# A change to a kernel

A Trainium2 kernel in Tile. Each change is traced through the code before it is run; then its result is given, and at the end why.

## The inputs

From the reference program:

~~~python
kernel_name = 'mk_adj_preln_d2_adj_128_8f1b4a'
~~~

The reference program's inputs, by name, type and shape:

~~~text
x: float32 [16, 1024, 128]
adj: float32 [1024, 1024]
L0_gnn_weight: float32 [128, 128]
L0_gnn_bias: float32 [128]
L1_gnn_w3_w: float32 [128, 256]
L1_gnn_w3_b: float32 [128]
L1_gnn_u3_w: float32 [128, 128]
L1_gnn_u3_b: float32 [128]
L1_gnn_w4_w: float32 [128, 256]
L1_gnn_w4_b: float32 [128]
L1_gnn_w5_w: float32 [128, 256]
L1_gnn_w5_b: float32 [128]
L1_gnn_u5_w: float32 [128, 128]
L1_gnn_u5_b: float32 [128]
~~~

## The kernel

This version passes the check below.

~~~python
from contextlib import ExitStack
import concourse.bass as bass
import concourse.tile as tile
from concourse import mybir
from concourse._compat import with_exitstack
from concourse.masks import make_identity
F32 = mybir.dt.float32
AF = mybir.ActivationFunctionType
ALU = mybir.AluOpType
PSUM = bass.MemoryType.PSUM
P = 128
HALF = 512
BLK = 256
STEPS = 5
EPS = 1e-5
SQ = 32
NSQ = P // SQ
W3A, W3B, W4A, W4B, W5A, W5B, U3, U5, WG = range(9)
B3, B4, B5, BU3, BU5 = range(5)
EARLY = (
    ("=p3", "p3"),
    ("=p2", "p2"),
    ("a3", "q3", "+", "q4"),
    ("a9", "p3", "+", "a3"),
    ("a10", "p2", "-", "a3"),
    ("a1", "q1", "-", "q3"),
    ("a7", "p3", "-", "a1"),
    ("a2", "q1", "+", "q2"),
    ("a8", "p2", "+", "a2"),
    ("a4", "q1", "+", "q4"),
    ("=q4", "q4"),
    ("a13", "p4", "+", "a9"),
)
LATE = (
    ("a6 a5", "p23", "+", "q23"),
    ("a15", "p1", "+", "a8"),
    ("a18", "p4", "+", "a15"),
    ("a16", "a18", "-", "a2"),
    ("a17", "a16", "+", "a1"),
    ("=p1", "p1"),
    ("=p4", "p4"),
    ("a19", "q4", "+", "a18"),
    ("a14", "p1", "-", "a7"),
    ("a11", "q2", "+", "a3"),
    ("a12", "a13", "+", "a10"),
)
FORM = {a: i for i, a in enumerate(" ".join(f[0] for f in EARLY + LATE).split())}
PRODUCTS = (
    ("T", "=p3", 1, 0),
    ("U", "=p2", 1, 1),
    ("V", "a9", 2, 0),
    ("W", "a10", 2, 1),
    ("X", "a3", 3, 0),
    ("R", "a7", 1, 0),
    ("S", "a8", 1, 1),
    ("D1", "a4", 4, 0),
    ("D2", "=q4", 4, 0),
    ("O", "a13", 3, 0),
    ("Y", "a1", 1, 0),
    ("Z", "a2", 1, 1),
    ("M", "a5", 2, 0),
    ("N", "a6", 2, 1),
    ("J", "a16", 4, 0),
    ("K", "a17", 1, 0),
    ("L", "a18", 1, 1),
    ("A1", "=p1", 3, 0),
    ("A2", "=p4", 3, 0),
    ("F", "a19", 4, 0),
    ("H", "a14", 1, 0),
    ("I", "a15", 1, 1),
    ("E", "a11", 2, 0),
    ("G", "=q4", 2, 1),
    ("B", "a12", 1, 0),
    ("C", "=p4", 1, 1),
)
RIGHT = {p[0]: i for i, p in enumerate(PRODUCTS)}
OPENS = {"T": 1, "V": 2, "X": 3, "D1": 4, "J": 4, "F": 4}
RIGHT_SUMS = (
    ("N", "R24", "-", "R14"),
    ("Z", "R21", "-", "R24"),
    ("T", "R31", "-", "R34"),
    ("B", "R32", "+", "R33"),
    ("G", "R44", "-", "R34"),
    ("S", "N", "-", "R21"),
    ("t0", "R13", "+", "R14"),
    ("J", "R12", "+", "t0"),
    ("t1", "R23", "+", "R24"),
    ("K", "J", "-", "t1"),
    ("H", "t1", "-", "t0"),
    ("t2", "R31", "+", "R33"),
    ("R", "H", "-", "t2"),
    ("Y", "R", "-", "R12"),
    ("t3", "R12", "+", "R32"),
    ("M", "t3", "-", "R42"),
    ("t4", "K", "+", "B"),
    ("W", "t4", "-", "R22"),
    ("O", "R42", "-", "t4"),
    ("U", "W", "+", "R21"),
    ("X", "W", "m", "R34"),
    ("V", "O", "-", "R34"),
    ("A2", "R41", "-", "O"),
    ("F", "O", "+", "R43"),
    ("L", "t1", "-", "F"),
    ("I", "R14", "-", "L"),
    ("t5", "t1", "-", "R44"),
    ("C", "R43", "-", "t5"),
    ("t6", "R11", "+", "S"),
    ("D1", "t6", "-", "R"),
    ("D2", "A2", "-", "D1"),
)
SINGLES = (("A1", 0, 0), ("E", 1, 1))
ANY, BLOCK, HOLD = range(3)
FREE = (7, 10, 17, 24)
PLAIN = ((0, 0), (1, 1), (0, 1), (1, 0))
UNITS = ((1, 0), (1, 1), (0, 0), (0, 1))
@with_exitstack
def tile_two_gnn_layers(
    ctx: ExitStack,
    tc: tile.TileContext,
    x: bass.AP,
    adjT: bass.AP,
    weights: bass.AP,
    biases: bass.AP,
    gbias: bass.AP,
    out: bass.AP,
):
    nc = tc.nc
    pin = tc.keep_in_program_order
    B, N, D = x.shape
    NC = N // P
    NH = N // HALF
    CH = HALF // P
    NB = N // BLK
    SB = BLK // P
    pairs = B // 2
    const = ctx.enter_context(tc.tile_pool(name="const", bufs=1))
    pre = ctx.enter_context(tc.tile_pool(name="pre", bufs=4))
    nat = ctx.enter_context(tc.tile_pool(name="nat", bufs=4))
    flip = ctx.enter_context(tc.tile_pool(name="flip", bufs=2))
    tr = ctx.enter_context(tc.tile_pool(name="tr", bufs=6))
    agg = ctx.enter_context(tc.tile_pool(name="agg", bufs=1))
    work = ctx.enter_context(tc.tile_pool(name="work", bufs=4))
    small = ctx.enter_context(tc.tile_pool(name="small", bufs=2))
    dram = ctx.enter_context(tc.tile_pool(name="dram", bufs=1, space=bass.MemoryType.DRAM))
    ps_m = ctx.enter_context(tc.tile_pool(name="ps_m", bufs=1, space=PSUM))
    ps_g = ctx.enter_context(tc.tile_pool(name="ps_g", bufs=4, space=PSUM))
    def dma(out, in_):
        pin(nc.sync.dma_start(out=out, in_=in_))
    def by_slots(ap):
        return ap.rearrange("(p c) d -> p c d", c=NC)
    def load_x(b, parts=1):
        xt = pre.tile([P, NC, D], F32, tag="xt", name=f"xt_{b}")
        for k in range(parts):
            cs = bass.ts(k, NC // parts)
            dma(xt[:, cs], by_slots(x[b])[:, cs])
        return xt
    right_op = const.tile([P, len(PRODUCTS), SB, BLK], F32, tag="right", name="right_op")
    forms = const.tile([P, len(FORM), SB, D], F32, tag="forms", name="forms")
    raw = [[None] * NH for _ in range(NB)]
    def load_adj(i, g):
        if g == 0:
            t = nat.tile([P, N], F32, tag="hN", name=f"raw_{i}")
        else:
            first = len(FORM) - (NB - i) * 2 * SB
            t = forms[:, first : first + 2 * SB].rearrange("p s j d -> p (s j d)")
        raw[i][g] = t.rearrange("p (c n) -> p c n", c=SB)
        dma(raw[i][g], adjT[:, bass.ts(i, SB), bass.ts(g, HALF)])
    xts = {0: load_x(0, 2)}
    load_adj(0, 0)
    xts[1] = load_x(1)
    for g in range(NH):
        for i in range(NB):
            if (i, g) != (0, 0):
                load_adj(i, g)
    for b in range(2, 4):
        xts[b] = load_x(b)
    for name, i, j in SINGLES:
        dma(right_op[:, RIGHT[name]], adjT[:, bass.ts(i, SB), bass.ts(j, BLK)])
    gb = const.tile([P, D], F32, tag="gb", name="gb")
    dma(gb, gbias.to_broadcast([P, D]))
    w_sb = const.tile([P, 9, D], F32, tag="w", name="w_sb")
    dma(w_sb, weights)
    b_sb = const.tile([P, 5], F32, tag="b", name="b_sb")
    dma(b_sb, biases)
    mhalf = const.tile([P, NC], F32, tag="mhalf", name="mhalf")
    pin(nc.gpsimd.memset(mhalf, -0.5))
    ident = const.tile([P, P], F32, tag="ident", name="ident")
    make_identity(nc, ident)
    between = {}
    def adj_sums(first, last):
        def operand(name):
            if name in RIGHT:
                return right_op[:, RIGHT[name]]
            if name in between:
                return between[name]
            i, j = int(name[1]) - 1, int(name[2]) - 1
            return raw[i][j // 2][:, :, bass.ts(j % 2, BLK)]
        for dst, a, op, b in RIGHT_SUMS[first:last]:
            if dst not in RIGHT:
                tag = "rz"[len(between) % 2]
                t = work.tile([P, HALF], F32, tag=tag, name=f"between_{dst}")
                between[dst] = t.rearrange("p (c n) -> p c n", c=SB)
            o = operand(dst)
            if op == "+":
                pin(nc.vector.tensor_add(o, operand(a), operand(b)))
            elif op == "-":
                pin(nc.vector.tensor_sub(o, operand(a), operand(b)))
            else:
                pin(
                    nc.vector.scalar_tensor_tensor(
                        o, operand(a), -1.0, operand(b), ALU.mult, ALU.subtract
                    )
                )
    bsum = const.tile([P, 3], F32, tag="bsum", name="bsum")
    def weight_sums():
        for wa, wb in ((W3A, W3B), (W4A, W4B), (W5A, W5B)):
            pin(nc.vector.tensor_add(w_sb[:, wa, :], w_sb[:, wa, :], w_sb[:, wb, :]))
        pin(nc.vector.tensor_sub(w_sb[:, W3A, :], w_sb[:, W3A, :], w_sb[:, W4A, :]))
        for i, (ba, bb) in enumerate(((B3, BU3), (B4, BU3), (B5, BU5))):
            pin(nc.vector.tensor_add(bsum[:, i : i + 1], b_sb[:, ba : ba + 1], b_sb[:, bb : bb + 1]))
    def normalize(dst, src, nm, then, in_halves=False):
        stats, mv, ve, rstd, nmr = {}, {}, {}, {}, {}
        every, first, second = range(NC), range(CH), range(CH, NC)
        def statistics(i, cs):
            if i not in stats:
                stats[i] = small.tile([P, NC, 6], F32, tag="stats", name=f"stats_{nm}{i}")
            for c in cs:
                pin(nc.vector.bn_stats(stats[i][:, c, :], src[i][:, c, :]))
        def scales(i, cs=every):
            if i not in mv:
                mv[i] = small.tile([P, NC, 2], F32, tag="mv", name=f"mv_{nm}{i}")
                ve[i] = small.tile([P, NC], F32, tag="ve", name=f"ve_{nm}{i}")
                rstd[i] = small.tile([P, NC], F32, tag="rstd", name=f"rstd_{nm}{i}")
                nmr[i] = small.tile([P, NC], F32, tag="nmr", name=f"nmr_{nm}{i}")
            for c in cs:
                pin(nc.vector.bn_aggr(mv[i][:, c, :], stats[i][:, c, :]))
            part = slice(cs[0], cs[-1] + 1)
            pin(nc.vector.tensor_scalar_add(ve[i][:, part], mv[i][:, part, 1], EPS))
            pin(nc.gpsimd.tensor_tensor(rstd[i][:, part], ve[i][:, part], mhalf[:, part], ALU.pow))
        def shift(i, cs=every):
            part = slice(cs[0], cs[-1] + 1)
            pin(
                nc.vector.scalar_tensor_tensor(
                    nmr[i][:, part], mv[i][:, part, 0], -1.0, rstd[i][:, part], ALU.mult, ALU.mult
                )
            )
        def relu(i, cs=every):
            for c in cs:
                pin(
                    nc.scalar.activation(
                        dst[i][:, :, c, :],
                        src[i][:, c, :].rearrange("p (a e) -> p a e", e=SQ),
                        AF.Relu,
                        bias=nmr[i][:, c : c + 1],
                        scale=rstd[i][:, c : c + 1],
                    )
                )
        yield ANY
        if in_halves:
            for cs in (first, second):
                statistics(0, cs)
                scales(0, cs)
            shift(0, first)
            relu(0, first)
            statistics(1, first)
            shift(0, second)
            relu(0, second)
            statistics(1, second)
            scales(1)
            shift(1)
            relu(1)
            then(0)
            then(1)
            return
        statistics(0, first)
        yield ANY
        statistics(0, second)
        yield ANY
        scales(0)
        yield ANY
        statistics(1, first)
        yield ANY
        shift(0)
        relu(0, first)
        statistics(1, second)
        yield ANY
        relu(0, second)
        then(0)
        scales(1)
        yield ANY
        shift(1)
        relu(1, first)
        yield ANY
        relu(1, second)
        then(1)
    def make_forms(hN, which):
        def operand(name):
            names = name.split()
            if names[0] in FORM:
                f = forms[:, FORM[names[0]] : FORM[names[0]] + len(names)]
                return f.rearrange("p i s (a e) -> p a (i s) e", e=SQ)
            h, first, last = hN["pq".index(name[0])], int(name[1]), int(name[-1])
            return h[:, :, (first - 1) * SB : last * SB, :]
        def piece(form):
            def run():
                o = operand(form[0])
                if len(form) == 2:
                    pin(nc.scalar.copy(o, operand(form[1])))
                elif form[2] == "+":
                    pin(nc.vector.tensor_add(o, operand(form[1]), operand(form[3])))
                else:
                    pin(nc.vector.tensor_sub(o, operand(form[1]), operand(form[3])))
            return run
        return [piece(f) for f in which]
    def aggregate(hN, nm, place, spare=False):
        banks = {}
        late = make_forms(hN, LATE)
        def halves(bank):
            return banks[bank].rearrange("p (h n) -> p h n", h=2)
        def multiply(k):
            name, form, bank, half = PRODUCTS[k]
            opens = OPENS.get(name)
            if opens:
                if spare and opens < 3:
                    banks[bank] = ps_g.tile([P, HALF], F32, tag="pg", name=f"b{name}_{nm}")
                else:
                    banks[bank] = ps_m.tile([P, HALF], F32, tag=f"b{bank}", name=f"b{name}_{nm}")
            for c in range(SB):
                pin(
                    nc.tensor.matmul(
                        halves(bank)[:, half],
                        forms[:, FORM[form], c, :],
                        right_op[:, RIGHT[name], c, :],
                        start=bool(opens) and c == 0,
                        stop=c == SB - 1,
                        skip_group_check=True,
                    )
                )
        def pair_of(bank, name):
            t = agg.tile([P, 2, BLK], F32, tag="tap", name=f"{name}_{nm}", bufs=4)
            pin(nc.scalar.copy(t, halves(bank)))
            return t
        def one_of(bank, name):
            t = agg.tile([P, BLK], F32, tag=name, name=f"{name}_{nm}")
            pin(nc.scalar.copy(t, halves(bank)[:, 0]))
            return t
        def scratch(name):
            return agg.tile([P, BLK], F32, tag=name, name=f"{name}_{nm}")
        def add(o, a, b):
            pin(nc.vector.tensor_add(o, a, b))
        def sub(o, a, b):
            pin(nc.vector.tensor_sub(o, a, b))
        def both(t):
            return t.unsqueeze(1).to_broadcast([P, 2, BLK])
        mT, m, v = [], {}, {}
        def blocks(i):
            return mT[i].rearrange("p (j n) -> p j n", j=NB)
        def outputs():
            for i in range(2):
                mT.append(agg.tile([P, N], F32, tag="mT", name=f"mT_{nm}_{i}", bufs=2))
                for j in range(NB):
                    m["PQ"[i] + str(j + 1)] = blocks(i)[:, j]
                m["PQ"[i]] = mT[i].rearrange("p (g h n) -> p g h n", g=2, h=2)[:, :, 1, :]
        def follow(n):
            if n == 2:
                v["tu"] = pair_of(1, "tu")
            elif n == 4:
                v["vw"] = pair_of(2, "vw")
            elif n == 5:
                v["x"] = one_of(3, "x")
            elif n == 6:
                outputs()
                v["c"] = scratch("c")
                add(v["c"], v["vw"][:, 0], v["vw"][:, 1])
            elif n == 7:
                v["rs"] = pair_of(1, "rs")
                add(m["P1"], v["tu"][:, 0], v["tu"][:, 1])
                sub(m["P1"], m["P1"], v["c"])
            elif n == 10:
                v["g"] = one_of(3, "g")
            elif n == 11:
                sub(m["Q1"], halves(4)[:, 0], v["rs"][:, 0])
                sub(m["Q1"], m["Q1"], v["rs"][:, 1])
            elif n == 12:
                v["yz"] = pair_of(1, "yz")
                v["o"] = scratch("o")
                sub(v["o"], v["g"], v["c"])
            elif n == 14:
                v["mn"] = pair_of(2, "mn")
                add(m["Q"], v["yz"], both(v["x"]))
            elif n == 15:
                v["j"] = one_of(4, "j")
            elif n == 16:
                v["f"] = scratch("f")
                add(v["f"], v["mn"][:, 0], v["mn"][:, 1])
                sub(v["f"], v["f"], v["x"])
            elif n == 17:
                v["kl"] = pair_of(1, "kl")
                add(m["Q1"], m["Q1"], v["f"])
                sub(m["P3"], v["j"], v["o"])
            elif n == 19:
                add(m["Q3"], v["kl"][:, 0], v["kl"][:, 1])
                sub(m["Q3"], m["Q3"], v["j"])
            elif n == 20:
                sub(m["Q3"], m["Q3"], v["f"])
                add(m["P1"], halves(3)[:, 0], m["P1"])
            elif n == 22:
                v["hi"] = pair_of(1, "hi")
                add(m["Q3"], halves(4)[:, 0], m["Q3"])
            elif n == 24:
                sub(m["P3"], m["P3"], v["hi"][:, 0])
                sub(m["P3"], m["P3"], v["hi"][:, 1])
            elif n == 25:
                sub(m["Q"], halves(2), m["Q"])
            elif n == 26:
                add(m["P"], halves(1), both(v["o"]))
        for k in range(len(PRODUCTS)):
            multiply(k)
            follow(k + 1)
            if k < len(late):
                late[k]()
            place(k + 1)
        return mT
    def aggregate_plainly(hN, nm, place):
        mT = [agg.tile([P, N], F32, tag="mT", name=f"mT_{nm}_{i}", bufs=2) for i in range(2)]
        k = 0
        for g in range(NH):
            for i in range(2):
                bank = ps_g.tile([P, HALF], F32, tag="pg", name=f"pq_{nm}_{i}_{g}")
                for c in range(NC):
                    pin(
                        nc.tensor.matmul(
                            bank,
                            hN[i][:, c, :],
                            raw[c // SB][g][:, c % SB],
                            start=c == 0,
                            stop=c == NC - 1,
                        )
                    )
                    if c == CH - 1:
                        k += 1
                        place(k)
                pin(nc.scalar.copy(mT[i][:, bass.ts(g, HALF)], bank))
                k += 1
                place(k)
        return mT
    def scratch_for(kind, nm):
        scratch = dram.tile([P, N], F32, tag=f"{kind}_{nm}", name=f"{kind}_{nm}")
        return scratch, scratch.rearrange("(a y) (k f) -> k y a f", a=NSQ, k=NSQ)
    def by_blocks(hN, k):
        return hN[bass.ts(k, SQ)].rearrange("y a j e -> y a (j e)")
    def natural_tile(nm, tag="hN"):
        return nat.tile([P, NSQ, NC, SQ], F32, tag=tag, name=f"{tag}_{nm}")
    def squares_of_half(sq, g):
        return sq[:, :, bass.ts(g, CH), :].rearrange("p k j e -> p j k e")
    def transposed_half(hT, g):
        return hT[:, bass.ts(g, HALF)].rearrange("p (j k e) -> p j k e", j=CH, k=NSQ)
    def natural_from(hT, nm):
        stored = {}
        for i in (1, 0):
            sq = flip.tile([P, NSQ, NC, SQ], F32, tag="sq", name=f"sq_{nm}_{i}")
            for g in range(NH):
                pin(nc.vector.transpose(squares_of_half(sq, g), transposed_half(hT[i], g)))
            scratch, stored[i] = scratch_for("fn", f"{nm}_{i}")
            dma(scratch, sq.rearrange("p k j e -> p (k j e)"))
        hN = {}
        for i in (1, 0):
            hN[i] = natural_tile(f"{nm}_{i}")
            for k in range(NSQ):
                dma(by_blocks(hN[i], k), stored[i][k])
        return [hN[0], hN[1]]
    def transposed_from(scratch, nm):
        sq = flip.tile([P, NSQ, NC, SQ], F32, tag="sq", name=f"sqt_{nm}")
        dma(sq.rearrange("p k j e -> p (k j e)"), scratch)
        hT = tr.tile([P, N], F32, tag="hT", name=f"hT_{nm}")
        def squares(g):
            return lambda: pin(nc.vector.transpose(transposed_half(hT, g), squares_of_half(sq, g)))
        return hT, [squares(g) for g in range(NH)]
    parked = {}
    x1s = {}
    begun = set()
    fixed = {}
    todo = []
    background = {"gen": None, "kind": None}
    def proceed():
        background["kind"] = next(background["gen"], None)
    def put(k, *pieces):
        fixed.setdefault(k, []).extend(pieces)
    def place(k):
        for piece in fixed.pop(k, ()):
            piece()
        if k in FREE or k in ("r1", "r3", "z2"):
            if todo and k in (10, 17, 24, "z2"):
                todo.pop(0)()
            elif background["kind"] == ANY:
                proceed()
    def prelude(pair, kept=None):
        both = (2 * pair, 2 * pair + 1)
        for b in both:
            if b not in xts:
                xts[b] = load_x(b)
        xt = [xts.pop(b) for b in both]
        yield ANY
        yield ANY
        while pair % 2 == 0 and pair > 2 and pair - 2 not in begun:
            yield HOLD
        h0 = [natural_tile(f"a{b}", "hP") for b in both]
        if kept is not None:
            slots = [h.rearrange("p a j e -> p (a j e)").rearrange("p (j d) -> p j d", d=D) for h in h0]
            h0 = [s.rearrange("p j (a e) -> p a j e", e=SQ) for s in slots]
        def add_bias(i):
            for c in range(NC):
                pin(nc.gpsimd.tensor_add(xt[i][:, c, :], xt[i][:, c, :], gb))
        yield from normalize(h0, xt, f"a{pair}", add_bias, in_halves=pair == 0)
        background["h"] = h0
        yield BLOCK
        if kept is not None:
            aT = aggregate_plainly(slots, f"a{pair}", place)
        else:
            aT = aggregate(h0, f"a{pair}", background["place"], spare=True)
        for i, g in PLAIN:
            yield ANY
            pt = ps_g.tile([P, CH, D], F32, tag="pg", name=f"po_{both[i]}_{g}")
            for j in range(CH):
                pin(
                    nc.tensor.matmul(
                        pt[:, j, :],
                        aT[i][:, bass.ts(g * CH + j, P)],
                        w_sb[:, WG, :],
                        start=True,
                        stop=True,
                    )
                )
            half = xt[i][:, bass.ts(g, CH), :]
            pin(nc.vector.tensor_add(half, pt, half))
        for i, b in enumerate(both):
            x1s[b] = dram.tile([P, NC, D], F32, tag=f"x1d_{b}", name=f"x1d_{b}")
        hN = [natural_tile(f"b{b}", "hP") for b in both]
        parked[pair] = []
        def park(i):
            scratch, blocks = scratch_for("ft", f"{both[i]}")
            for k in range(NSQ):
                dma(blocks[k], by_blocks(hN[i], k))
            dma(x1s[both[i]], xt[i])
            parked[pair].append((scratch, blocks))
        yield from normalize(hN, xt, f"b{pair}", park)
        if kept is not None:
            kept[pair] = hN
    def preludes(first):
        for pair in range(first, pairs):
            yield from prelude(pair)
    def gates(mT, hT, nm):
        def view(t, u):
            return t[u[0]][:, bass.ts(u[1], HALF)]
        def add(bank, w, moving, start, stop):
            pin(
                nc.tensor.matmul(
                    bank, w_sb[:, w, :], moving, start=start, stop=stop, skip_group_check=True
                )
            )
        banks, rh, z = {}, {}, {}
        for k, u in enumerate(UNITS):
            tag = f"{nm}_{u[0]}{u[1]}"
            pg = ps_g.tile([P, HALF], F32, tag="pg", name=f"pr_{tag}")
            add(pg, W4A, view(mT, u), True, False)
            add(pg, U3, view(hT, u), False, True)
            r = work.tile([P, HALF], F32, tag="r", name=f"r_{tag}")
            pin(nc.scalar.activation(r, pg, AF.Sigmoid, bias=bsum[:, 1:2]))
            pin(nc.vector.tensor_mul(r, r, view(hT, u)))
            banks[u], rh[u] = pg, r
            place(f"r{k}")
        for k, u in enumerate(UNITS):
            add(banks[u], W3A, view(mT, u), False, True)
            t = work.tile([P, HALF], F32, tag="z", name=f"z_{nm}_{u[0]}{u[1]}")
            pin(nc.scalar.activation(t, banks[u], AF.Sigmoid, bias=bsum[:, 0:1]))
            z[u] = t
            place(f"z{k}")
        for u in UNITS:
            tag = f"{nm}_{u[0]}{u[1]}"
            pg = ps_g.tile([P, HALF], F32, tag="pg", name=f"pv_{tag}")
            add(pg, W5A, view(mT, u), True, False)
            add(pg, U5, rh[u], False, True)
            hv = work.tile([P, HALF], F32, tag="hv", name=f"hv_{tag}", bufs=3)
            pin(nc.scalar.activation(hv, pg, AF.Tanh, bias=bsum[:, 2:3]))
            h = view(hT, u)
            pin(nc.vector.tensor_sub(hv, hv, h))
            pin(nc.vector.tensor_mul(hv, hv, z[u]))
            pin(nc.vector.tensor_add(h, h, hv))
    state = {}
    def begin(i, pair, hN):
        state[i] = {"pair": pair, "step": 0, "hN": hN}
    def transposes(i, pair):
        both = {k: transposed_from(parked[pair][k][0], f"{2 * pair + k}") for k in (1, 0)}
        state[i]["next hT"] = [both[k][0] for k in range(2)]
        return both[1][1] + both[0][1]
    GATE_PLACES = ("r0", "r0", "r0", "r1", "r2", "r3", "z0", "z0", "z1", "z2", "z2", "z3")
    def step(i):
        st = state[i]
        pair, n = st["pair"], st["step"]
        nm = f"{pair}_{n}"
        if n == 0:
            st["hT"] = st.pop("next hT")
        hT = st["hT"]
        last = n == STEPS - 1
        final = last and pair == pairs - 1
        follower = pair + 2
        new = None
        if last and follower < pairs:
            for k, piece in zip(("r0", "r1", "r2", "r3"), transposes(i, follower)):
                put(k, piece)
            new = [natural_tile(f"{follower}_{k}", "hP") for k in range(2)]
            for k in (1, 0):
                for q in range(NSQ):
                    dma(by_blocks(new[k], q), parked[follower][k][1][q])
        if final:
            st["x1"] = [load_x1(2 * pair + k) for k in range(2)]
        mT = aggregate(st["hN"], nm, place)
        begun.add(pair)
        if background["kind"] == HOLD:
            proceed()
        other = state[1 - i]
        block = background["kind"] == BLOCK
        following = background["h"] if block else other["hN"] if other["pair"] is not None else None
        if following is not None:
            for k, piece in zip(GATE_PLACES, make_forms(following, EARLY)):
                put(k, piece)
        gates(mT, hT, nm)
        if final:
            finish(pair, hT)
            st["pair"] = None
            return
        for piece in fixed.pop("layout", ()):
            piece()
        hN = natural_from(hT, nm)
        st["step"] += 1
        st["hN"] = hN
        if last:
            for k in range(2):
                todo.extend(output(2 * pair + k, hN[k]))
            if new is not None:
                nxt = st["next hT"]
                begin(i, follower, new)
                state[i]["next hT"] = nxt
            else:
                st["pair"] = None
        if block:
            ops = dict(zip(range(14, 26), make_forms(other["hN"], EARLY)))
            background["place"] = lambda k: ops[k]() if k in ops else None
            proceed()
            for k in range(1, 5):
                put(k, proceed)
    def load_x1(b):
        x1 = pre.tile([P, NC, D], F32, tag="xt", name=f"x1_{b}")
        dma(x1, x1s[b])
        return x1
    def finish(pair, hT):
        x1 = state[pair % 2]["x1"]
        banks = {}
        for k, (i, g) in enumerate(UNITS):
            banks[i, g] = ps_m.tile([P, CH, D], F32, tag=f"b{k + 1}", name=f"pf_{i}_{g}")
            half = x1[i][:, bass.ts(g, CH), :]
            pin(
                nc.tensor.matmul(
                    banks[i, g], ident, half, start=True, stop=False, skip_group_check=True
                )
            )
        for i, g in UNITS:
            for j in range(CH):
                pin(
                    nc.tensor.matmul(
                        banks[i, g][:, j, :],
                        hT[i][:, bass.ts(g * CH + j, P)],
                        ident,
                        start=False,
                        stop=True,
                        skip_group_check=True,
                    )
                )
            half = x1[i][:, bass.ts(g, CH), :]
            pin(nc.scalar.copy(half, banks[i, g]))
            dma(by_slots(out[2 * pair + i])[:, bass.ts(g, CH)], half)
    def output(b, h):
        x1 = load_x1(b)
        def piece(g):
            def run():
                js = bass.ts(g, CH)
                part = x1[:, js, :].rearrange("p j (a e) -> p a j e", e=SQ)
                pin(nc.vector.tensor_add(part, part, h[:, :, js, :]))
                if g == NH - 1:
                    dma(by_slots(out[b]), x1)
            return run
        return [piece(g) for g in range(NH)]
    kept = {}
    one, two = prelude(0, kept), prelude(1, kept)
    def run(gen, n=1):
        for _ in range(n):
            next(gen, None)
    def later(gen, n=1):
        return lambda: run(gen, n)
    run(one, 4)
    put(1, lambda: adj_sums(0, 5))
    put(2, lambda: adj_sums(5, 10))
    put(3, lambda: adj_sums(10, 15))
    put(4, later(two, 5))
    put(5, later(two, 2))
    put(6, later(two, 2))
    put(7, later(two, 2), lambda: adj_sums(15, 19))
    put(8, lambda: adj_sums(19, 23))
    run(one)
    def begin_first():
        begin(0, 0, kept[0])
        early = make_forms(kept[0], EARLY)
        for piece in early[:4]:
            piece()
        put(7, *early[4:8])
        put(8, *early[8:])
        squares = transposes(0, 0)
        put(4, squares[0], squares[1])
        put(5, squares[2], squares[3])
    put(1, later(one, 4))
    put(2, later(one, 2))
    put(3, later(one, 2))
    put(4, later(one, 2), lambda: adj_sums(23, 27))
    put(5, later(one, 2), lambda: adj_sums(27, len(RIGHT_SUMS)))
    put(6, begin_first)
    run(two)
    weight_sums()
    def begin_second():
        begin(1, 1, kept[1])
        put("layout", *transposes(1, 1))
        background["gen"] = preludes(2)
        proceed()
    for k in range(1, 5):
        put(k, later(two))
    for k in range(6, 22, 2):
        put(k, later(two))
    put(22, begin_second)
    state[1] = {"pair": None}
    step(0)
    step(1)
    while any(st["pair"] is not None for st in state.values()):
        for i in range(2):
            if state[i]["pair"] is not None:
                step(i)
    for piece in todo:
        piece()
def kernel(**inputs):
    import numpy as np
    import concourse.bacc as bacc
    from concourse.bass_utils import run_bass_kernel_spmd
    def at(name):
        return np.asarray(inputs[name])
    B, N, D = at("x").shape
    nch = N // P
    adj = at("adj").reshape(P, nch, P, nch)
    mats = []
    for name in ("L1_gnn_w3_w", "L1_gnn_w4_w", "L1_gnn_w5_w"):
        w = at(name)
        mats += [w[:, :D].T, w[:, D:].T]
    mats += [at("L1_gnn_u3_w").T, at("L1_gnn_u5_w").T, at("L0_gnn_weight")]
    cols = [at(f"L1_gnn_{n}_b") for n in ("w3", "w4", "w5", "u3", "u5")]
    laid = {
        "x": at("x"),
        "adjT": adj.transpose(2, 3, 1, 0).reshape(P, nch, N),
        "weights": np.stack(mats, axis=1),
        "biases": np.stack(cols, axis=1),
        "gbias": at("L0_gnn_bias").reshape(1, D),
    }
    nc = bacc.Bacc("TRN2", target_bir_lowering=False, num_devices=1)
    arrays, args = {}, []
    for name, a in laid.items():
        a = np.ascontiguousarray(a)
        arrays[f"in_{name}_dram"] = a
        args.append(nc.dram_tensor(f"in_{name}_dram", a.shape, mybir.dt.from_np(a.dtype), kind="ExternalInput").ap())
    args.append(nc.dram_tensor("out_0_dram", (B, N, D), F32, kind="ExternalOutput").ap())
    with tile.TileContext(nc) as tc:
        tile_two_gnn_layers(tc, *args)
    r = run_bass_kernel_spmd(nc, [arrays], core_ids=[0])
    return r.results[0]["out_0_dram"]
~~~

## The check

Each version is built for the chip and then run in the instruction-level simulator with its race detector on. The run must end, and the outputs must be finite and agree with the reference within bounds. A version can fail by a data race, a semaphore race, a deadlock, NaN or inf, wrong values, a read of memory that it has not written, or a refusal by the build. The simulator fills memory that was never written with NaN and refuses most reads of bytes that still belong to an earlier tile. Tile gives a tile its slot at its first write; tiles of one tag take their slots in the order in which the code first writes them, while other ready work may be reordered; a deadlock over slots is found when the kernel is built. The race detector takes semaphore waits and drains, with what follows from them, as order. Queue order serves between TensorE's matmuls and transposes, except in the row-tile case below; on another engine it does not order a compute instruction's write after an earlier compute instruction's read, whatever the distance. It also counts as data races, when nothing orders them, two engines on one PSUM bank and 32-partition quadrant, reads included; two matmuls from different row tiles of one tiling mode into one bank and quadrant; and two Pool instructions in which different Q7 cores both read or both write the same 16 partitions, the cores being counted from each operand's start partition. A wait on an engine's compute instruction covers its earlier compute instructions. Most reads of SBUF or PSUM bytes last written under another tensor's name are refused, padding included.

## Change 1, to the kernel above

~~~diff
--- before.py
+++ after.py
@@ -164,7 +164,10 @@
             first = len(FORM) - (NB - i) * 2 * SB
             t = forms[:, first : first + 2 * SB].rearrange("p s j d -> p (s j d)")
         raw[i][g] = t.rearrange("p (c n) -> p c n", c=SB)
-        dma(raw[i][g], adjT[:, bass.ts(i, SB), bass.ts(g, HALF)])
+        parts = SB if (i, g) == (0, 0) else 1
+        for k in range(parts):
+            cs = bass.ts(k, SB // parts)
+            dma(raw[i][g][:, cs], adjT[:, bass.ts(i, SB), bass.ts(g, HALF)][:, cs])
     xts = {0: load_x(0, 2)}
     load_adj(0, 0)
     xts[1] = load_x(1)
@@ -269,8 +272,6 @@
             scales(1)
             shift(1)
             relu(1)
-            then(0)
-            then(1)
             return
         statistics(0, first)
         yield ANY
@@ -285,8 +286,8 @@
         statistics(1, second)
         yield ANY
         relu(0, second)
+        scales(1)
         then(0)
-        scales(1)
         yield ANY
         shift(1)
         relu(1, first)
@@ -340,8 +341,8 @@
             t = agg.tile([P, 2, BLK], F32, tag="tap", name=f"{name}_{nm}", bufs=4)
             pin(nc.scalar.copy(t, halves(bank)))
             return t
-        def one_of(bank, name):
-            t = agg.tile([P, BLK], F32, tag=name, name=f"{name}_{nm}")
+        def one_of(bank, name, tag=None):
+            t = agg.tile([P, BLK], F32, tag=tag or name, name=f"{name}_{nm}")
             pin(nc.scalar.copy(t, halves(bank)[:, 0]))
             return t
         def scratch(name):
@@ -378,8 +379,10 @@
                 sub(m["P1"], m["P1"], v["c"])
             elif n == 10:
                 v["g"] = one_of(3, "g")
+            elif n == 9:
+                v["d"] = one_of(4, "d", "j")
             elif n == 11:
-                sub(m["Q1"], halves(4)[:, 0], v["rs"][:, 0])
+                sub(m["Q1"], v["d"], v["rs"][:, 0])
                 sub(m["Q1"], m["Q1"], v["rs"][:, 1])
             elif n == 12:
                 v["yz"] = pair_of(1, "yz")
@@ -477,6 +480,7 @@
             return lambda: pin(nc.vector.transpose(transposed_half(hT, g), squares_of_half(sq, g)))
         return hT, [squares(g) for g in range(NH)]
     parked = {}
+    bias_of = {}
     x1s = {}
     begun = set()
     fixed = {}
@@ -511,7 +515,10 @@
         def add_bias(i):
             for c in range(NC):
                 pin(nc.gpsimd.tensor_add(xt[i][:, c, :], xt[i][:, c, :], gb))
-        yield from normalize(h0, xt, f"a{pair}", add_bias, in_halves=pair == 0)
+        if kept is not None:
+            bias_of[pair] = lambda: [add_bias(i) for i in range(2)]
+        then = add_bias if kept is None else lambda i: None
+        yield from normalize(h0, xt, f"a{pair}", then, in_halves=pair == 0)
         background["h"] = h0
         yield BLOCK
         if kept is not None:
@@ -629,6 +636,8 @@
             finish(pair, hT)
             st["pair"] = None
             return
+        if last and not final:
+            st["x1"] = [load_x1(2 * pair + k) for k in range(2)]
         for piece in fixed.pop("layout", ()):
             piece()
         hN = natural_from(hT, nm)
@@ -636,7 +645,7 @@
         st["hN"] = hN
         if last:
             for k in range(2):
-                todo.extend(output(2 * pair + k, hN[k]))
+                todo.extend(output(2 * pair + k, st["x1"][k], hN[k]))
             if new is not None:
                 nxt = st["next hT"]
                 begin(i, follower, new)
@@ -679,8 +688,7 @@
             half = x1[i][:, bass.ts(g, CH), :]
             pin(nc.scalar.copy(half, banks[i, g]))
             dma(by_slots(out[2 * pair + i])[:, bass.ts(g, CH)], half)
-    def output(b, h):
-        x1 = load_x1(b)
+    def output(b, x1, h):
         def piece(g):
             def run():
                 js = bass.ts(g, CH)
@@ -703,9 +711,9 @@
     put(3, lambda: adj_sums(10, 15))
     put(4, later(two, 5))
     put(5, later(two, 2))
-    put(6, later(two, 2))
+    put(6, later(two, 2), lambda: bias_of[0]())
     put(7, later(two, 2), lambda: adj_sums(15, 19))
-    put(8, lambda: adj_sums(19, 23))
+    put(8, lambda: adj_sums(19, 23), lambda: bias_of[1]())
     run(one)
     def begin_first():
         begin(0, 0, kept[0])
~~~

### Trace

1. Hunks in order.
 - `load_adj`: the DMA for (0,0) becomes two DMAs over dim c of `raw[0][0]` (tag hN); the others keep one.
 - `normalize`, halves branch: `then(0)`, `then(1)` go.
 - `normalize`, ordinary branch: `scales(1)` now stands before `then(0)` (tags mv, ve, rstd, nmr of `small`, bufs=2).
 - `one_of` takes an optional tag.
 - `follow`: n == 9 copies bank 4 half 0 to `v["d"]` under tag "j" of `agg` (bufs=1); n == 11 reads that SBUF tile.
 - `bias_of` is a new dict; for `kept` pairs (0, 1) `then` does nothing and the bias is deferred.
 - `step`: x1 loads (tag xt, bufs=4) move ahead of `natural_from`; `output` receives them.
 - `put(6)` and `put(8)` of the first plain aggregation run the two deferred biases.

2. Adjacency load. The constants imply N = 1024 if NB = 4 (names R11 to R44), so NC=8, SB=2, CH=4, NH=2. For (0,0) `parts` = 2: k=0 gives cs 0:1, k=1 gives cs 1:2. Destination `raw[0][0][:, cs]` is [128,1,512], and the source `adjT[:, 0:2, 0:512][:, cs]` is the same shape. Together they cover c = 0 and 1, that is all 1024 columns of the tile. For the others cs = 0:2, the whole. Destinations are disjoint in SBUF and partitions stay in dim 0, as the Trainium skill's SBUF page asks. Is a reader able to see only one part landed? Readers `raw[c // SB][g][:, c % SB]` are tracked per access by Tile, which emits a wait for whichever DMA wrote the bytes. Closed.

3. Bias of pair 0. Who reads `xt` with the bias? `nc.vector.tensor_add(half, pt, half)` in the PLAIN loop, after `aggregate_plainly`. Does the bias come before that? `aggregate_plainly` calls `place` twice for each of four (g,i): k = 1..8. `put(6, ..., lambda: bias_of[0]())` fires in the third bank's second place. The generator `one` then reaches the first `yield ANY` of the PLAIN loop; the adds come only in the following `later(one, 4)`. Is it too early? The readers of raw xt are `bn_stats` and `relu`, all traced by `run(one, 4)`: nexts 1 and 2 give the two plain yields, 3 gives normalize's first yield, 4 runs the halves branch whole and stops at `yield BLOCK`. The bias follows them. The in-place write after ScalarE reads is a cross-engine dependency that Tile fills with a wait. Closed.

4. Bias of pair 1. Does `bias_of[1]` exist at place 8, and are the reads of xt traced by then? It is set during next 3 of `two`. Nexts: place 4 gives 5, place 5 gives 2 (7), place 6 gives 2 (9), place 7 gives 2 (11). Yields of `two`: two plain ones; in normalize, start (3), statistics first (4), statistics second (5), scales (6), statistics(1, first) (7), shift/relu first (8), relu second plus `scales(1)` (9), relu(1, first) (10); then next 11 runs `relu(1, second)`, the no-op `then(1)`, and stops at BLOCK. Place 8 therefore adds after every raw read. The `run(two)` that resumes it comes later, and its PLAIN adds later still. Each bias is added once: `then` is a lambda returning None for kept pairs, and pairs from 2 still get `add_bias`. Python closure: `xt` and `add_bias` belong to each generator frame, so pairs do not mix. Closed.

5. GpSimd legality of the deferred adds: `xt[i][:, c, :]` with `gb`, all SBUF, all 128 partitions from partition 0. Every core reads and writes its own 16 partitions, so no cross-core overlap arises. `gb` is loaded by DMA earlier in the trace.

6. `scales(1)` before `then(0)`. Does it read unwritten stats? `bn_aggr(mv[1][:, c], stats[1][:, c])` for c 0..7 needs both halves; `statistics(1, first)` and `statistics(1, second)` are traced in earlier segments. Tag order: no `yield` lies between `scales(1)` and `then(0)`, and neither `add_bias` nor `park` touches `small`. First writes per tag keep their order, so no slot cycle appears. For `park`, DMA reads of hN[0] and xt[0] are independent of mv/rstd of index 1. On Pool, the pow now precedes 8 bias adds on other buffers. Closed.

7. `v["d"]`. Which product is ninth? T,U,V,W,X,R,S,D1,D2: the ninth is D2. D1 opens bank 4 with start at c=0; D2 accumulates without start into the same half. So at n=9 half 0 is complete, and J, the next user, is the fifteenth. No product in 10 and 11 (O, Y) touches bank 4, so the value equals what n=11 formerly read. The `elif n == 9` standing behind `n == 10` has no effect. Operands of `sub(m["Q1"], v["d"], v["rs"][:, 0])` are [128,256] fp32 SBUF, legal on VectorE.

8. Tag "j", one slot. Could d and j wait on each other? Per aggregate: d is written at n=9 and last read by the first sub at n=11; j is written at n=15 and last read at n=19. In the next aggregate, d waits for the n=19 read. Each wait points to an instruction earlier in pinned order. Shapes match, so the slot is equally large. No later line reads `v["d"]`, so no read of the slot as j occurs. Closed.

9. Bank 4 collision: the ScalarE copy at n=9 comes before J's opening under a new `ps_m` tile of tag b4, bufs=1. That tile waits for the old one's release, which depends on the copy. Products 10 to 14 write banks 3, 1, 1, 2, 2. No same-bank pair remains unordered.

10. Moved x1 loads. `if last and not final` stands after the `final` return, so `st["x1"]` is set whenever `todo.extend(output(..., st["x1"][k], ...))` runs. `begin` replaces `state[i]`, but `st` still names the old dict, and the use comes before it anyway. Contents: `x1s[b]` was written in `park` of its own prelude, long before step 4.

11. Can the moved load block the SP queue? It waits for a slot of tag xt, 4 buffers. Between the new and old positions lie the "layout" pieces (`transposes(1, 1)`: sq and hT) and `natural_from` (sq, dram, hN). None of them accesses a `pre` tile, so every accessor of the slot's earlier owner that preceded the load before still precedes it. The order of first writes in tag xt is also the same: k=0 then k=1, and the block `proceed()` comes after. All waits point backward in the pinned order; no cycle. `todo` pieces popped at later places belong to tiles whose order against the loads has not changed. Closed.

12. Weighing: no step leaves an open fault. Space does not grow, since d shares tag "j". The riskiest new access is the deferred in-place bias of pair 1, closed by the 5+2+2+2 = 11 nexts that bring `two` to `yield BLOCK` before place 8. Next is the shared slot "j", closed by d's last read at n == 11 ahead of j's write at n == 15. The forecast is a pass.

Verdict before the run: it passes the check (chance of passing: 95 in 100).

### Result

The version passed the check. It also gave the right result on a Trainium2 chip.

## Why change 1 passed

A near version deadlocked:

~~~text
DeadlockException: Deadlock detected!
Tile x1_3_3409 (needed by I-3410, InstDMACopy from kernel.py::148) is waiting for a slot of tag 'xt' of pool 'pre' (bufs=4); all of that tag's slots are held by x1_1_3165, x1_2_3407, xt_8_2849, xt_9_2851.
Tile j_2_0_3591 (needed by I-3592, InstTensorCopy from kernel.py::346) is waiting for a slot of tag 'j' of pool 'agg' (bufs=1); all of that tag's slots are held by d_2_0_3561.
Tile bF_2_0_3612 (needed by I-3613, InstMatmult from kernel.py::331) is waiting for a slot of tag 'b4' of pool 'ps_m' (bufs=1); all of that tag's slots are held by bJ_2_0_3588.
[cut]
~~~

From that version to this one:

~~~diff
--- before.py
+++ after.py
@@ -624,6 +624,4 @@
         mT = aggregate(st["hN"], nm, place)
         begun.add(pair)
-        if last and not final:
-            st["x1"] = [load_x1(2 * pair + k) for k in range(2)]
         if background["kind"] == HOLD:
             proceed()
@@ -639,4 +637,6 @@
             st["pair"] = None
             return
+        if last and not final:
+            st["x1"] = [load_x1(2 * pair + k) for k in range(2)]
         for piece in fixed.pop("layout", ()):
             piece()
~~~

The place most at risk is the early load of x1 for an output, because tag `xt` has four slots. When pair 0 ends, `todo` receives four pieces: two for x1_0, two for x1_1. The next step is the last of pair 1. Its `place` calls pop at 10, 17, 24 and "z2", so the fourth piece, the last add on x1_1 and `dma(by_slots(out[b]), x1)`, is traced inside `gates`.

In this version `st["x1"] = [load_x1(2 * pair + k) for k in range(2)]` stands after `gates(mT, hT, nm)` and the `final` return. All four pieces therefore precede the loads of x1_2 and x1_3.

The near version loads right after `aggregate`, when only three pieces have been traced. x1_0 is finished after 17, so x1_2 gets its slot. x1_3 needs another, but the message shows x1_1, x1_2, xt_8 and xt_9 holding all four. x1_1 can be freed only by the "z2" piece, which the code pins behind the waiting load. The lines on `j` and `b4` belong to pair 2's step 0 and are likely consequences: their holders wait on work behind the stuck load.

The rules come from the code (`bufs=4`, `pin`, the pops) and the message. The kernel before the change was protected by loading inside `output`, after `natural_from`.

The trace in hindsight. The forecast was right. Step 11 decided it: from the old load position to the new one it found only the "layout" pieces and `natural_from`, none touching a `pre` tile, so the accessors of earlier `xt` owners keep their place. It did not name the pop at "z2", the nearest edge of that argument, and step 12 ranked the deferred bias and the shared slot "j" as the riskiest instead. Recounted: 5+2+2+2 = 11 nexts, banks 3, 1, 1, 2, 2 for products 10 to 14, D2 ninth, J fifteenth, last read of j at n == 19. All hold. The result settles the slot doubts on "xt" and "j", and the chip run gave the right values.

To carry over. When a load into a pinned, slot-limited tag is moved earlier, list the deferred pieces that last use the present slot owners and find the exact `place` that pops the last one. If the load can get its slot only from the owner that this last piece finishes, and the piece's last use of that owner is pinned on the same queue as the load, as the store is here, the load must be traced after that pop.
